# Splitting the last expert block of the last tile into two half blocks, with the schedule and drain of all engines adapted

A Trainium2 kernel in raw Bass, reviewed for correctness before it was run.

## The reference

~~~python
import numpy as np
import jax
import jax.numpy as jnp
def _softmax(x, axis=-1):
    return jax.nn.softmax(x, axis=axis)
def _gelu(x):
    return jax.nn.gelu(x, approximate=True)
def _silu(x):
    return jax.nn.silu(x)
def _sigmoid(x):
    return jax.nn.sigmoid(x)
def _layernorm(x, axis=-1, eps=1e-05):
    m = jnp.mean(x, axis=axis, keepdims=True)
    v = jnp.var(x, axis=axis, keepdims=True)
    return (x - m) / jnp.sqrt(v + eps)
def _scatter_add(tgt, idx, src, axis=0):
    return tgt.at[idx].add(src)
def _segment_sum(src, seg, n):
    return jax.ops.segment_sum(src, seg, n)
kernel_name = 'mk_early_fusion_d1_tok_img768_r4_19c204'
def setup_inputs(seed: int=0):
    np.random.seed(seed)
    _w = jnp.asarray
    def _rec_inputs():
        import jax
        import jax.numpy as jnp
        _rk = jax.random.key(seed)
        x = -0.000222058 + 0.999998 * jax.random.normal(jax.random.fold_in(_rk, 1), (16, 3, 96, 96), jnp.float32)
        txt = 0.00118357 + 0.999382 * jax.random.normal(jax.random.fold_in(_rk, 2), (16, 77, 192), jnp.float32)
        return (x, txt)
    x, txt = _rec_inputs()
    def _L0_tok_setup():
        import jax, jax.numpy as jnp
        import numpy as np
        B, C, H, W = (32, 3, 128, 128)
        PH, PW = (16, 16)
        EMBED = 192
        PATCH_DIM = C * PH * PW
        key = jax.random.key(seed)
        k1, k2, k3 = jax.random.split(key, 3)
        x = jax.random.normal(k1, (B, C, H, W), dtype=jnp.float32)
        proj_w = jax.random.normal(k2, (EMBED, PATCH_DIM), dtype=jnp.float32) * PATCH_DIM ** (-0.5)
        proj_b = jax.random.normal(k3, (EMBED,), dtype=jnp.float32) * 0.01
        return {'x': x, 'proj_w': proj_w, 'proj_b': proj_b}
    _L0_tok_all = _L0_tok_setup()
    _L0_tok_in = {k: v for k, v in _L0_tok_all.items() if k in ('proj_w', 'proj_b')}
    del _L0_tok_all
    def _L0_attn_setup():
        import jax, jax.numpy as jnp
        import numpy as np
        B, N, C = (32, 577, 192)
        H = 12
        D = C // H
        key = jax.random.key(seed)
        ks = jax.random.split(key, 4)
        x = jax.random.normal(ks[0], (B, N, C), dtype=jnp.float32)
        w_qkv = jax.random.normal(ks[1], (C, 3 * C), dtype=jnp.float32) * C ** (-0.5)
        b_qkv = jnp.zeros((3 * C,), dtype=jnp.float32)
        scale = jnp.ones((H,), dtype=jnp.float32) * D ** (-0.5)
        w_proj = jax.random.normal(ks[2], (C, C), dtype=jnp.float32) * C ** (-0.5)
        b_proj = jnp.zeros((C,), dtype=jnp.float32)
        return {'x': x, 'w_qkv': w_qkv, 'b_qkv': b_qkv, 'scale': scale, 'w_proj': w_proj, 'b_proj': b_proj}
    _L0_attn_all = _L0_attn_setup()
    _L0_attn_in = {k: v for k, v in _L0_attn_all.items() if k in ('w_qkv', 'b_qkv', 'scale', 'w_proj', 'b_proj')}
    del _L0_attn_all
    def _L0_ffn_setup():
        import jax, jax.numpy as jnp
        import numpy as np
        E = 16
        D = 192
        K = D // 2
        SI = 2 * D
        B, N = (8, 1024)
        def _moe_mlp(x, gw, uw, dw):
            return jax.nn.silu(x @ gw) * (x @ uw) @ dw
        key = jax.random.key(seed)
        ks = jax.random.split(key, 20)
        s = lambda fan_in: 1.0 / np.sqrt(fan_in)
        inp = {}
        inp['hidden_states'] = jax.random.normal(ks[0], (B, N, D), jnp.float32)
        inp['posembed'] = jax.random.normal(ks[1], (E, D), jnp.float32)
        inp['pos_w'] = jax.random.uniform(ks[2], (D, D), jnp.float32, -s(D), s(D))
        inp['pos_b'] = jax.random.uniform(ks[3], (D,), jnp.float32, -s(D), s(D))
        inp['gate_w'] = jax.random.uniform(ks[4], (D, D), jnp.float32, -s(D), s(D))
        inp['gate_b'] = jax.random.uniform(ks[5], (D,), jnp.float32, -s(D), s(D))
        inp['eg_w'] = jax.random.uniform(ks[6], (E, K, D), jnp.float32, -s(K), s(K))
        inp['eu_w'] = jax.random.uniform(ks[7], (E, K, D), jnp.float32, -s(K), s(K))
        inp['ed_w'] = jax.random.uniform(ks[8], (E, D, D), jnp.float32, -s(D), s(D))
        inp['sg_w'] = jax.random.uniform(ks[9], (D, SI), jnp.float32, -s(D), s(D))
        inp['su_w'] = jax.random.uniform(ks[10], (D, SI), jnp.float32, -s(D), s(D))
        inp['sd_w'] = jax.random.uniform(ks[11], (SI, D), jnp.float32, -s(SI), s(SI))
        inp['ln_g'] = jnp.ones((D,), jnp.float32)
        inp['ln_b'] = jnp.zeros((D,), jnp.float32)
        inp['m1_w'] = jax.random.uniform(ks[12], (D, D), jnp.float32, -s(D), s(D))
        inp['m1_b'] = jax.random.uniform(ks[13], (D,), jnp.float32, -s(D), s(D))
        inp['m2_w'] = jax.random.uniform(ks[14], (D, D), jnp.float32, -s(D), s(D))
        inp['m2_b'] = jax.random.uniform(ks[15], (D,), jnp.float32, -s(D), s(D))
        return inp
    _L0_ffn_all = _L0_ffn_setup()
    _L0_ffn_in = {k: v for k, v in _L0_ffn_all.items() if k in ('posembed', 'pos_w', 'pos_b', 'gate_w', 'gate_b', 'eg_w', 'eu_w', 'ed_w', 'sg_w', 'su_w', 'sd_w', 'ln_g', 'ln_b', 'm1_w', 'm1_b', 'm2_w', 'm2_b')}
    del _L0_ffn_all
    return {'x': x, 'txt': txt, 'L0_tok_proj_w': _L0_tok_in['proj_w'], 'L0_tok_proj_b': _L0_tok_in['proj_b'], 'L0_attn_w_qkv': _L0_attn_in['w_qkv'], 'L0_attn_b_qkv': _L0_attn_in['b_qkv'], 'L0_attn_scale': _L0_attn_in['scale'], 'L0_attn_w_proj': _L0_attn_in['w_proj'], 'L0_attn_b_proj': _L0_attn_in['b_proj'], 'L0_ffn_posembed': _L0_ffn_in['posembed'], 'L0_ffn_pos_w': _L0_ffn_in['pos_w'], 'L0_ffn_pos_b': _L0_ffn_in['pos_b'], 'L0_ffn_gate_w': _L0_ffn_in['gate_w'], 'L0_ffn_gate_b': _L0_ffn_in['gate_b'], 'L0_ffn_eg_w': _L0_ffn_in['eg_w'], 'L0_ffn_eu_w': _L0_ffn_in['eu_w'], 'L0_ffn_ed_w': _L0_ffn_in['ed_w'], 'L0_ffn_sg_w': _L0_ffn_in['sg_w'], 'L0_ffn_su_w': _L0_ffn_in['su_w'], 'L0_ffn_sd_w': _L0_ffn_in['sd_w'], 'L0_ffn_ln_g': _L0_ffn_in['ln_g'], 'L0_ffn_ln_b': _L0_ffn_in['ln_b'], 'L0_ffn_m1_w': _L0_ffn_in['m1_w'], 'L0_ffn_m1_b': _L0_ffn_in['m1_b'], 'L0_ffn_m2_w': _L0_ffn_in['m2_w'], 'L0_ffn_m2_b': _L0_ffn_in['m2_b']}
def reference(x, txt, L0_tok_proj_w, L0_tok_proj_b, L0_attn_w_qkv, L0_attn_b_qkv, L0_attn_scale, L0_attn_w_proj, L0_attn_b_proj, L0_ffn_posembed, L0_ffn_pos_w, L0_ffn_pos_b, L0_ffn_gate_w, L0_ffn_gate_b, L0_ffn_eg_w, L0_ffn_eu_w, L0_ffn_ed_w, L0_ffn_sg_w, L0_ffn_su_w, L0_ffn_sd_w, L0_ffn_ln_g, L0_ffn_ln_b, L0_ffn_m1_w, L0_ffn_m1_b, L0_ffn_m2_w, L0_ffn_m2_b):
    import jax
    import jax.numpy as jnp
    def _L0_tok_ref(x, proj_w, proj_b):
        import jax, jax.numpy as jnp
        import numpy as np
        B, C, H, W = (32, 3, 128, 128)
        PH, PW = (16, 16)
        EMBED = 192
        PATCH_DIM = C * PH * PW
        b, c, h, w = x.shape
        nh, nw = (h // PH, w // PW)
        patches = x.reshape(b, c, nh, PH, nw, PW)
        patches = patches.transpose(0, 2, 4, 1, 3, 5).reshape(b, nh * nw, c * PH * PW)
        out = jnp.einsum('blp,ep->ble', patches, proj_w) + proj_b
        return out
    def _L0_attn_ref(x, w_qkv, b_qkv, scale, w_proj, b_proj):
        import jax, jax.numpy as jnp
        import numpy as np
        B, N, C = (32, 577, 192)
        H = 12
        D = C // H
        b, n, c = x.shape
        h = scale.shape[0]
        d = c // h
        qkv = (x @ w_qkv + b_qkv).reshape(b, n, 3, h, d)
        q = qkv[:, :, 0]
        k = qkv[:, :, 1]
        v = qkv[:, :, 2]
        attn = jnp.einsum('bihd,bjhd->bhij', q, k) * scale[None, :, None, None]
        if n > 1:
            mask = jnp.zeros((n, n), dtype=bool).at[1:, 1:].set(jnp.eye(n - 1, dtype=bool))
            attn = jnp.where(mask[None, None], -jnp.inf, attn)
        attn = jax.nn.softmax(attn, axis=-1)
        out = jnp.einsum('bhij,bjhd->bihd', attn, v).reshape(b, n, c)
        return out @ w_proj + b_proj
    def _L0_ffn_ref(hidden_states, posembed, pos_w, pos_b, gate_w, gate_b, eg_w, eu_w, ed_w, sg_w, su_w, sd_w, ln_g, ln_b, m1_w, m1_b, m2_w, m2_b):
        import jax, jax.numpy as jnp
        import numpy as np
        E = 16
        D = 192
        K = D // 2
        SI = 2 * D
        B, N = (8, 1024)
        def _moe_mlp(x, gw, uw, dw):
            return jax.nn.silu(x @ gw) * (x @ uw) @ dw
        pe = jax.nn.softmax(posembed @ pos_w + pos_b, axis=-1)
        y = _moe_mlp(hidden_states, sg_w, su_w, sd_w)
        for i in range(E):
            gate_feature = hidden_states * pe[i] @ gate_w + gate_b
            gate_weight, gate_idx = jax.lax.top_k(gate_feature, K)
            gate_weight = jax.nn.softmax(gate_weight, axis=-1)
            gathered = jnp.take_along_axis(hidden_states, gate_idx, axis=-1)
            y = y + _moe_mlp(gathered * gate_weight, eg_w[i], eu_w[i], ed_w[i])
        mu = jnp.mean(y, axis=-1, keepdims=True)
        var = jnp.mean(jnp.square(y - mu), axis=-1, keepdims=True)
        yn = (y - mu) * jax.lax.rsqrt(var + 1e-06) * ln_g + ln_b
        return jax.nn.silu(yn @ m1_w + m1_b) @ m2_w + m2_b
    h = _L0_tok_ref(x, L0_tok_proj_w, L0_tok_proj_b)
    h = jnp.concatenate([h, txt], axis=1)
    h = h + _L0_attn_ref(_layernorm(h, axis=-1), L0_attn_w_qkv, L0_attn_b_qkv, L0_attn_scale, L0_attn_w_proj, L0_attn_b_proj)
    h = h + _L0_ffn_ref(_layernorm(h, axis=-1), L0_ffn_posembed, L0_ffn_pos_w, L0_ffn_pos_b, L0_ffn_gate_w, L0_ffn_gate_b, L0_ffn_eg_w, L0_ffn_eu_w, L0_ffn_ed_w, L0_ffn_sg_w, L0_ffn_su_w, L0_ffn_sd_w, L0_ffn_ln_g, L0_ffn_ln_b, L0_ffn_m1_w, L0_ffn_m1_b, L0_ffn_m2_w, L0_ffn_m2_b)
    return h
_drawn_inputs = setup_inputs
def setup_inputs(seed=0):
    import zlib
    import numpy as np
    out = dict(_drawn_inputs(seed))
    spreads = {'L0_attn_b_qkv': (0.0, 0.1),
     'L0_attn_scale': (0.25, 0.2),
     'L0_attn_b_proj': (0.0, 0.1),
     'L0_ffn_ln_g': (1.0, 0.2),
     'L0_ffn_ln_b': (0.0, 0.449)}
    factors = {'L0_tok_proj_b': 8.0,
     'L0_ffn_posembed': 8.0,
     'L0_ffn_pos_w': 8.0,
     'L0_ffn_pos_b': 22.76,
     'L0_ffn_gate_w': 8.0,
     'L0_ffn_gate_b': 8.0,
     'L0_ffn_eg_w': 8.0,
     'L0_ffn_eu_w': 8.0,
     'L0_ffn_ed_w': 8.0,
     'L0_ffn_m1_b': 4.347}
    for name, (base, spread) in spreads.items():
        noise = np.random.default_rng([zlib.crc32(name.encode()), seed]).standard_normal(out[name].shape)
        drawn = base * np.exp(spread * noise) if base else spread * noise
        out[name] = jnp.asarray(drawn.astype(out[name].dtype))
    for name, factor in factors.items():
        out[name] = (out[name] * factor).astype(out[name].dtype)
    return out
~~~

## The kernel before

This version passed the check below.

Parts that the change does not touch are left out, as marked.

~~~python
from contextlib import ExitStack
import concourse.bass as bass
from concourse import mybir
F32 = mybir.dt.float32
BF16 = mybir.dt.bfloat16
U16 = mybir.dt.uint16
U8 = mybir.dt.uint8
ALU = mybir.AluOpType
ACT = mybir.ActivationFunctionType
AX_X = mybir.AxisListType.X
IMAGES, CHANNELS, SIDE, PATCH = 16, 3, 96, 16
PATCHES = (SIDE // PATCH) ** 2
TEXT = 77
TOK = PATCHES + TEXT
TOKENS = IMAGES * TOK
PDIM = CHANNELS * PATCH * PATCH
PCH = PDIM // 128
D = 192
HALF = D // 2
HEADS, DH = 12, 16
HG = HEADS // 4
EXPERTS = 16
TOP = D // 2
ROUNDS = TOP // 8
SHARED = 2 * D
GRP = 4
BPT = EXPERTS // GRP
COLS = GRP * TOP
TILE = 128
OCT = 16
PER = TILE // OCT
LO, HI = 16, D // 16
TILES = TOKENS // TILE
REST = TOKENS - TILES * TILE
PACK = TILE // REST
BANDS = EXPERTS // PACK
assert REST == OCT and PACK == PER
KINDS = 2 * PER + 1
LOW_P = 32
REST_UNITS = SHARED // D + BANDS
UNITS = EXPERTS + SHARED // D
NEG = -3.0e38
MASKED = -1.0e30
EPS1, EPS2 = 1e-5, 1e-6
def build(nc, patches, txt, w_patch, b_patch, w_qk, scale, w_v, w_o, pos_t, w_pos, w_gate, b_gate, w_shared,
          w_sdown, w_exp, w_down, w_m1, w_m2, cols, ident_in, place_in, code_in, mask_in, out):
    tok_d = nc.dram_tensor("tok_d", [TOKENS, D], F32, kind="Internal").ap()
    norm_d = nc.dram_tensor("norm_d", [TOKENS, D], F32, kind="Internal").ap()
    normt_d = nc.dram_tensor("normt_d", [HALF, 2, TOKENS], F32, kind="Internal").ap()
    digit_d = nc.dram_tensor("digit_d", [2, 2, 2, TILE, COLS], BF16, kind="Internal").ap()
    with ExitStack() as ctx:
        def sb(name, shape, dt=F32):
            return ctx.enter_context(nc.sbuf_tensor(name, shape, dt))
        def sem(name):
            return ctx.enter_context(nc.semaphore(name))
# ... lines 56 to 71 left out
        ps = ctx.enter_context(nc.psum_tensor("ps", [128, 8, 512], F32))
# ... lines 73 to 80 left out
def attention(nc, patches, txt, w_patch, b_patch, w_qk, scale, w_v, w_o, pos_t, w_pos, w_gate, b_gate, mask_in,
              tok_d, norm_d, normt_d, ident, wgate, gatew, pe_col, rows, table, powers, ps, late, late_in, early_consts):
    with ExitStack() as ctx:
        def sb(name, shape, dt=F32):
            return ctx.enter_context(nc.sbuf_tensor(name, shape, dt))
        def sem(name):
            return ctx.enter_context(nc.semaphore(name))
# ... lines 88 to 150 left out
        EMBED_B, Q_B, K_B, SCORE_B, OUT_B, V_B = 0, 1, 2, 3, 6, 7
        early = early_consts + [(wpatch, w_patch), (bpatch, b_patch), (wqk, w_qk), (scl, scale), (wv, w_v), (wo, w_o),
                                (post, pos_t), (wpos, w_pos), (gatew, w_gate), (mask, mask_in), (wgate, b_gate)]
        EARLY = 16 * len(early)
# ... lines 155 to 185 left out
        def _(sp):
# ... lines 187 to 198 left out
            for dst, src in early:
                if dst is scl:
                    sp.dma_start(scl[:], bass.AP(tensor=scale.tensor, offset=0, ap=[[0, 128], [4, HG], [1, 4]])).then_inc(early_in, 16)
                elif dst is wgate:
                    sp.dma_start(wgate[HALF:HALF + 1, 1, :, :],
                                 bass.AP(tensor=b_gate.tensor, offset=0, ap=[[0, 1], [0, EXPERTS], [1, D]])).then_inc(early_in, 16)
                else:
                    sp.dma_start(dst[:], src).then_inc(early_in, 16)
            load_patches(0, 0)
            load_text(0, 0)
            load_patches(1, 1)
            def load_late(k):
                if k == 0:
                    for dst, src in late[2:]:
                        sp.dma_start(dst[:], src).then_inc(late_in, 16)
                if k in (1, IMAGES - 2):
                    dst, src = late[0 if k == 1 else 1]
                    sp.dma_start(dst[:], src).then_inc(late_in, 16)
                if k in (IMAGES - 1, IMAGES):
                    sp.wait_ge(filled, 2)
# ... lines 219 to 221 left out
                    sp.dma_start(dst, bass.AP(tensor=src.tensor, offset=src.offset,
                                              ap=[list(src.ap[0]), [0, dst.shape[1]], [1, COLS]])).then_inc(late_in, 16)
            def slot(k, par, a, b, c):
                if a is not None and among(a + 2):
# ... lines 226 to 316 left out
        def _(dve):
# ... lines 318 to 328 left out
            dve.wait_ge(setup_pe, 1)
            nc.vector.tensor_reduce(pstat[:, 0:1], ps[0:EXPERTS, 0, 0:D], AX_X, ALU.max, negate=True).then_inc(setup_vec, 1)
            dve.wait_ge(setup_act, 3)
            nc.vector.reciprocal(pstat[:, 2:3], pstat[:, 1:2]).then_inc(setup_vec, 1)
            dve.wait_ge(setup_vec, 3)
            nc.vector.tensor_scalar(pe_row[:], pe_row[:], pstat[:, 2:3], None, ALU.mult).then_inc(setup_vec, 1)
            def stats(i, src, bstats, m, counted, var):
# ... lines 336 to 338 left out
                nc.vector.bn_aggr(m[:], bstats[:]).then_inc(var, 1)
            def norm(i, src, m, done, n, dst, ready):
                dve.wait_ge(done, i + 1)
                nc.vector.tensor_scalar(dst[:], src, m[:, 0:1], rstd[:, n:n + 1], ALU.subtract, ALU.mult).then_inc(ready, 1)
            def slot(k, par, a, b, c):
                if a is not None:
# ... lines 345 to 348 left out
                if b is not None:
                    for q in range(HG):
                        dve.wait_ge(scored, HG * b + q + 1)
                        nc.vector.tensor_reduce(nmax[:, 4 * q:4 * q + 4], quad_view(q), AX_X, ALU.max,
                                                negate=True).then_inc(max_ready, 1)
                if c is not None:
                    dve.wait_ge(projected, c + 1)
# ... lines 356 to 395 left out
        def _(pe):
# ... lines 397 to 407 left out
            pe.wait_ge(zeroed, 4)
            def turn(src, bank, at):
                for k in range(2):
                    last = nc.tensor.transpose(ps[0:HALF, bank, at + 128 * k:at + 128 * k + TOK], src[:, HALF * k:HALF * (k + 1)],
# ... lines 412 to 425 left out
            def embed(a, par, steps=range(PCH + 1)):
                for ch in steps:
# ... lines 428 to 434 left out
                    else:
                        nc.tensor.matmul(ps[0:PATCHES, EMBED_B, 0:D], ones[0:1, 0:PATCHES], bpatch[:], start=False,
                                         stop=True).then_inc(embedded, 1)
            def slot(k, par, a, b, c):
                if c is not None:
# ... lines 440 to 443 left out
                if b is not None:
# ... lines 445 to 450 left out
                    for q in range(HG):
                        nc.tensor.matmul(ps[0:TOK, SCORE_B + q, 0:4 * TOK], qt[:, q, :], kz[:, q, :, :], start=False,
                                                stop=True).then_inc(scored, 1)
                if a is not None:
                    pe.wait_ge(normed, a + 1)
# ... lines 456 to 477 left out
                if b is not None:
# ... lines 479 to 481 left out
                    for hd in range(HEADS):
                        last = nc.tensor.matmul(ps[0:TOK, SCORE_B, hd * DH:(hd + 1) * DH], probt[:, hd, :],
                                                v[:, hd * DH:(hd + 1) * DH], start=True, stop=True)
                        if ahead and hd % 2 and 2 + hd // 2 <= PCH:
                            embed(a + 1, 1 - par, [2 + hd // 2])
                    last.then_inc(mixed, 1)
                if a is not None:
                    if later(a):
                        pe.wait_ge(v_ready, a)
                    for k2 in range(2):
                        last = nc.tensor.matmul(ps[0:TOK, V_B, 0:D], xt[:, k2, :], wv[:, k2, :], start=(k2 == 0), stop=(k2 == 1))
                    last.then_inc(v_done, 1)
            embed(0, 0)
            slots(pe, slot)
FINAL_ACT = {1: 0, 3: 1, 6: 2, 9: 3, 14: 4}
FINAL_PE = {5: 0, 8: 1, 13: 2}
FINAL_POOL = {0: 0, 2: 1, 10: 2, 15: 3}
TURN = 2
DOWN_LAG = 3
PREPARE = 8
REST_LIST = [(0, None, 0), (1, None, 1), (2, "band", 0), (3, "band", 1)]
assert len(REST_LIST) == REST_UNITS
MISC_B, LOOK_B, XG_B, GU_B, Y_B, CODE_B = 0, 1, 3, 4, 5, 6
def units_of(m):
    first = [(0, None, 0), (1, None, 1)] if m == 0 else []
    return first + [(2 + GRP * m + j, GRP * m + j, None) for j in range(GRP)]
def unit_spots(m):
    n = len(units_of(m))
    return [3 + 3 * j for j in range(n)] if n == 4 else [2 + 2 * j for j in range(n)]
def gate_spots():
    return {3: (0, 0), 6: (0, 1), 11: (1, 0), 14: (1, 1)}
def experts(nc, sb, sem, tok_d, norm_d, normt_d, digit_d, out, ident, wgate, gatew, pe_col, rows, table, wshared, wsdown, wexp, wdown,
            wm1, wm2, colv, place, powers, codef, ps):
    keys = sb("keys", [TILE, BPT, GRP, D])
    keys_rest = sb("keys_rest", [TILE, BANDS, D])
    vals = sb("vals", [TILE, 2, GRP, TOP])
    idx = sb("idx", [TILE, 2, GRP, TOP], U16)
    digits = sb("digits", [TILE, 2, 2, COLS], U16)
    dcode = sb("dcode", [TILE, 2, 2, 2, COLS], BF16)
    codew = sb("codew", [128, 2, 128], BF16)
    code = sb("code", [TILE, 4, 2, COLS], BF16)
    ntop = sb("ntop", [TILE, 2, GRP])
    esum = sb("esum", [TILE, 2, GRP])
    einv = sb("einv", [TILE, 2, GRP])
    ew = sb("ew", [TILE, 2, GRP, TOP])
    looked_s = sb("looked_s", [TILE, 4, COLS])
    picked = sb("picked", [TILE, 4, COLS])
    xs = sb("xs", [TILE, GRP, TOP])
    xw = sb("xw", [TILE, GRP, TOP])
    xwt = sb("xwt", [TOP, GRP, TILE])
    gu_s = sb("gu_s", [HALF, 2, 2, 2, TILE])
    tanh_s = sb("tanh_s", [HALF, 2, 2, TILE])
# ... lines 534 to 538 left out
    nt_rest = sb("nt_rest", [HALF, 2, REST])
    nt_packed = sb("nt_packed", [HALF + 1, 2, BANDS, PACK, REST])
    hr = sb("hr", [HALF, OCT, LO])
    rest = sb("rest", [HALF, OCT, LO])
# ... lines 543 to 563 left out
    looked, looked_out, picked_ready, placed = sem("looked"), sem("looked_out"), sem("picked_ready"), sem("placed")
    scaled, weighted, x_turned, xwt_ready = sem("scaled"), sem("weighted"), sem("x_turned"), sem("xwt_ready")
    gate_up, activated, half_hidden = sem("gate_up"), sem("activated"), sem("half_hidden")
    hidden, downed, biased = sem("hidden"), sem("downed"), sem("biased")
# ... lines 568 to 573 left out
    out_done = sem("out_done")
    nt_rest_in, packed = sem("nt_rest_in"), sem("packed")
    passed = sem("passed")
    TABLE = 16 * PER
    def steady(eng):
        eng.sem_inc(passed, 1)
    def slots(eng, slot):
        slot(0, 0, False)
        for g in range(3):
            slot(1, g, True)
        with eng.Fori(1, TILES - 1) as t:
            slot(t, 3, True)
            for g in range(3):
                slot(t + 1, g, True)
        slot(TILES - 1, 3, True)
        for g in range(BPT):
            slot(TILES, g, True)
    def is_rest(t):
        return isinstance(t, int) and t == 0
    def last_tile(t):
        return isinstance(t, int) and t == TILES
    def last_block(n):
        return isinstance(n, int) and n == BPT * TILES
    def parity(t, g):
        return 0 if is_rest(t) else (g + 1) % 2
    def block_no(t, g):
        return 0 if is_rest(t) else BPT * (t - 1) + g + 1
    def units_before(t):
        return 0 if is_rest(t) else REST_UNITS + UNITS * (t - 1)
    def pairs_before(t, g):
        return 0 if is_rest(t) else BANDS // 2 + 2 * (BPT * (t - 1) + g)
    def experts_of(n):
        return BANDS if isinstance(n, int) and n == 0 else GRP
    def start(t):
        return TILES * TILE if is_rest(t) else (t - 1) * TILE
    def mlps(t, g):
        m = (g - 1) % BPT
        tm = t if g else t - 1
        if is_rest(tm):
            return tm, REST_LIST, unit_spots(3)
        return tm, units_of(m), unit_spots(m)
    def gates_of(t, g):
        if is_rest(t):
            return {o: (2 + b, pair) for o, (b, pair) in gate_spots().items()}
        if g % 2 == 0 or last_tile(t):
            return {}
        return {o: (g - 1 + b, pair) for o, (b, pair) in gate_spots().items()}
    def gated_before(t, g):
        return pairs_before(t + 1, 0) + (4 if g in (2, 3) and not last_tile(t) else 0)
    with nc.Block() as block:
        @block.sync
        def _(sp):
            def load_tokens(t):
                for j in range(PER):
                    first = start(t) + (0 if is_rest(t) else j * OCT)
                    sp.dma_start(hr[HI * j:HI * (j + 1), :, :],
                                 norm_d[bass.ds(first, OCT), :].rearrange("o (hi lo) -> hi o lo", lo=LO)).then_inc(hr_in, 16)
            def load_gate(t):
                sp.dma_start(nt_gate[0:HALF, :, :], normt_d[:, :, bass.ds(start(t), TILE)]).then_inc(nt_gate_in, 16)
            def load_mlp(t):
                sp.dma_start(nt_mlp[:], normt_d[:, :, bass.ds(start(t), TILE)]).then_inc(nt_mlp_in, 16)
            def build_table(t, part):
                sp.wait_ge(split, t + 1)
                if not is_rest(t):
                    sp.wait_ge(looked, OCT * block_no(t, 0) - OCT // 2 * (1 - part))
                steady(sp)
                octs = slice(OCT // 2 * part, OCT // 2 * (part + 1))
                for j in range(PER):
                    sp.dma_start(table[HI * j:HI * (j + 1), octs, :, LO * j:LO * (j + 1)].rearrange("p o s l -> p (o s) l"),
                                 parts[HI * j:HI * (j + 1), octs].rearrange("p o s l -> p (o s) l")).then_inc(table_in[part], 16)
            sp.dma_start(nt_rest[:], normt_d[:, :, TILES * TILE:TOKENS]).then_inc(nt_rest_in, 16)
            load_tokens(0)
            load_gate(1)
            load_mlp(1)
            sp.dma_start(resid[0:REST, :], tok_d[TILES * TILE:TOKENS, :]).then_inc(resid_in, 16)
            sp.wait_ge(b_ones, 4)
            build_table(0, 0)
            build_table(0, 1)
            load_tokens(1)
            def slot(t, g, mlp):
                n, par = block_no(t, g), parity(t, g)
                if g == 1 and not last_tile(t):
                    sp.wait_ge(gated, pairs_before(t + 1, 0))
                    steady(sp)
                    sp.wait_ge(split, t + 1)
# ... lines 659 to 682 left out
                if g == 3:
                    sp.wait_ge(fin_ready, t)
                    steady(sp)
                    sp.dma_start(resid[:], tok_d[bass.ds(start(t), TILE), :]).then_inc(resid_in, 16)
                    if not last_tile(t):
                        build_table(t + 1, 0)
            slots(sp, slot)
            sp.wait_ge(out_done, 16 * TILES + 16)
        @block.vector
        def _(dve):
# ... lines 693 to 696 left out
            LAST_STEP = 2 * (2 * ROUNDS - 1) + 1
            def close_pair(pair):
                dve.wait_ge(chains[pair], LAST_STEP)
                dve.sem_clear(chains[pair])
            def close_block(n, par):
                many = experts_of(n)
                last = 1 if many > 2 else 0
                dve.wait_ge(chains[last], LAST_STEP)
                nc.vector.tensor_scalar(ntop[:, par, 0:many], vals[:, par, 0:many, 0], -1.0, None, ALU.mult)
                if not (isinstance(n, int) and n < 2):
                    dve.wait_ge(plain, n - 1)
                src = idx[:, par, 0:many].rearrange("p e r -> p (e r)")
                nc.vector.tensor_scalar(digits[:, par, 0, 0:many * TOP], src, 4, None, ALU.logical_shift_right)
                nc.vector.tensor_scalar(digits[:, par, 1, 0:many * TOP], src, LO - 1, None, ALU.bitwise_and).then_inc(ranked, 1)
                dve.sem_clear(chains[last])
            def slot(t, g, mlp):
                n, par = block_no(t, g), parity(t, g)
                many = experts_of(n)
                from_keys = keys_rest if is_rest(t) else keys[:, g]
                for pair in range(many // 2):
                    chain = chains[pair]
                    dve.wait_ge(keys_ready, pairs_before(t, g) + pair + 1)
                    if pair == 0 and not (isinstance(n, int) and n < 2):
                        dve.wait_ge(weights_ready, n - 1)
                    steady(dve)
                    done = 0
                    two = [2 * pair, 2 * pair + 1]
                    for r in range(ROUNDS):
                        at = slice(8 * r, 8 * r + 8)
                        for x, e in enumerate(two):
                            if r:
                                dve.wait_ge(chain, done - 1 + x)
                            nc.vector.max(vals[:, par, e, at], from_keys[:, e, :]).then_inc(chain, 1)
                        done += 2
                        for x, e in enumerate(two):
                            dve.wait_ge(chain, done - 1 + x)
                            found = nc.vector.max_index(idx[:, par, e, at], vals[:, par, e, at], from_keys[:, e, :])
                            if r < ROUNDS - 1:
                                nc.vector.match_replace(from_keys[:, e, :], vals[:, par, e, at], from_keys[:, e, :],
                                                        NEG).then_inc(chain, 1)
                        if r < ROUNDS - 1:
                            done += 2
                        if r == 0 and pair:
                            close_pair(0)
                        if r == 0 and pair == 0 and not (isinstance(n, int) and n < 2):
                            close_block(n - 1, 1 - par)
                    found.then_inc(chain, 1)
                    done += 1
                    assert done == LAST_STEP
                if last_block(n) or is_rest(t):
                    close_block(n, par)
            slots(dve, slot)
        @block.scalar
        def _(act):
            def keys_out(t, g, pair):
                act.wait_ge(gated, pairs_before(t, g) + pair + 1)
                nc.scalar.activation(keys_rest[:] if is_rest(t) else keys[:, g, 2 * pair:2 * pair + 2, :],
                                     ps[:, MISC_B, 0:2 * D].rearrange("p (e f) -> p e f", e=2),
                                     ACT.Copy).then_inc(keys_ready, 1)
            def turned_out(n):
                many = experts_of(n)
                act.wait_ge(x_turned, n + 1)
                nc.scalar.activation(xwt[:, 0:many], ps[0:TOP, MISC_B, 0:many * TILE].rearrange("p (e j) -> p e j", e=many),
                                     ACT.Copy).then_inc(xwt_ready, 1)
            def prepare(n, par):
                act.wait_ge(ranked, n + 1)
                if not isinstance(n, int) or n >= 2:
                    act.wait_ge(digits_out, 16 * n - 16)
                w = experts_of(n) * TOP
                nc.scalar.activation(dcode[:, par, :, 1, 0:w], digits[:, par, :, 0:w], ACT.Copy).then_inc(plain, 1)
            def exponentials(n, par, e):
                if e == 0 and (not isinstance(n, int) or n >= 2):
                    act.wait_ge(weighted, n - 1)
                ins = nc.scalar.activation(ew[:, par, e, :], vals[:, par, e, :], ACT.Exp, bias=ntop[:, par, e:e + 1],
                                           accum_out=esum[:, par, e:e + 1])
                if e == experts_of(n) - 1:
                    ins.then_inc(weights_ready, 1)
            def code_out(n, o, first):
                act.wait_ge(code_done, OCT * n + o + 1)
                if not first or o >= 4:
                    act.wait_ge(picked_ready, OCT * n + o - 3)
                w = experts_of(n) * TOP
                nc.scalar.activation(code[:, o % 4, :, 0:w], ps[:, CODE_B:CODE_B + 2, 0:w], ACT.Relu).then_inc(code_ready, 1)
            def slot(t, g, mlp):
                n, par = block_no(t, g), parity(t, g)
                tm, units, spots = mlps(t, g) if mlp else (None, [], [])
                gates = gates_of(t, g)
                for o in range(OCT):
                    act.wait_ge(looked, OCT * n + o + 1)
                    if mlp or o >= 4:
                        act.wait_ge(picked_ready, OCT * n + o - 3)
                    w = experts_of(n) * TOP
                    nc.scalar.activation(looked_s[:, o % 4, 0:w], ps[:, LOOK_B + o % 2, 0:w], ACT.Copy).then_inc(looked_out, 1)
                    if o + 2 < OCT:
                        code_out(n, o + 2, not mlp)
                    if o == TURN and mlp:
                        turned_out(n - 1)
                    if o == PREPARE and not last_block(n):
                        prepare(n + 1, 1 - par)
                    if o > PREPARE and o - PREPARE <= GRP and not last_block(n):
                        exponentials(n + 1, 1 - par, o - PREPARE - 1)
                    if o in gates:
                        keys_out(t + 1, *gates[o])
                    for (u, e, half), spot in zip(units, spots):
                        if spot == o:
                            activate(tm, u, e)
                    if g == 2 and o in FINAL_ACT:
                        final(t - 1, FINAL_ACT[o])
                if not last_block(n):
                    code_out(n + 1, 0, False)
                    code_out(n + 1, 1, False)
                scale_out(n, par)
                if mlp and g == 0:
                    y_taken(tm)
            def activate(tm, u, e):
                width = REST if is_rest(tm) and e is None else TILE
                act.wait_ge(gate_up, units_before(tm) + u + 1)
                if u >= 2 or not is_rest(tm):
                    act.wait_ge(hidden, units_before(tm) + u - 1)
                gu = ps[0:HALF, GU_B, :].rearrange("p (a c j) -> p a c j", a=2, c=2)
# ... lines 817 to 824 left out
            def scale_out(n, par):
                act.wait_ge(placed, OCT * n + OCT)
                act.wait_ge(inverted, n + 1)
                if not isinstance(n, int) or n >= 1:
                    act.wait_ge(weighted, n)
                for e in range(experts_of(n)):
                    ins = nc.scalar.activation(xs[:, e, :], ps[:, XG_B, e * TOP:(e + 1) * TOP], ACT.Copy,
                                               scale=einv[:, par, e:e + 1])
# ... lines 833 to 838 left out
            def final(t, step):
# ... lines 840 to 860 left out
                if step == 4:
                    act.wait_ge(m2_done, t + 1)
                    if not (isinstance(t, int) and t == 0):
                        act.wait_ge(fin_ready, t)
                    nc.scalar.activation(m2s[:], ps[:, MISC_B, 0:D], ACT.Copy, scale=0.5).then_inc(m2_out, 1)
            nc.scalar.activation(codew[:], codef[:], ACT.Copy).then_inc(b_codew, 1)
            keys_out(0, 0, 0)
            for g in range(2):
                for pair in range(2):
                    keys_out(1, g, pair)
            prepare(0, 0)
            for e in range(BANDS):
                exponentials(0, 0, e)
            code_out(0, 0, True)
            code_out(0, 1, True)
            slots(act, slot)
            turned_out(BPT * TILES)
            for u, e, half in units_of(BPT - 1):
                activate(TILES, u, e)
            y_taken(TILES)
            for step in range(5):
                final(TILES, step)
        @block.gpsimd
        def _(pool):
            def split_part(t, step):
                if step == 0:
                    pool.wait_ge(hr_in, 16 * PER * t + 16 * PER)
                    if not (isinstance(t, int) and t == 0):
                        for half_in in table_in:
                            pool.wait_ge(half_in, TABLE * t)
                    steady(pool)
                    nc.gpsimd.tensor_copy(parts[:, :, 0, :], hr[:]).then_inc(rounded, 1)
                if step == 1:
# ... lines 894 to 902 left out
            def hide(tm, u, e):
                width = REST if is_rest(tm) and e is None else TILE
                before = units_before(tm) + u
                pool.wait_ge(activated, before + 1)
                if u >= 2 or not is_rest(tm):
                    pool.wait_ge(downed, before - 1)
                w = slice(0, width)
# ... lines 910 to 928 left out
            def slot(t, g, mlp):
# ... lines 930 to 951 left out
                if mlp:
                    pool.wait_ge(x_turned, n)
                e = slice(0, experts_of(n))
                nc.gpsimd.tensor_tensor(xw[:, e], xs[:, e], ew[:, par, e], ALU.mult).then_inc(weighted, 1)
            def final(t, step):
# ... lines 957 to 973 left out
                if step == 3:
                    pool.wait_ge(m2_out, t + 1)
                    pool.wait_ge(resid_in, 16 * t + 16)
                    if not (isinstance(t, int) and t == 0):
                        pool.wait_ge(out_done, 16 * t)
                    r = slice(0, REST if is_rest(t) else TILE)
                    nc.gpsimd.tensor_tensor(fin[r], m2s[r], resid[r], ALU.add).then_inc(fin_ready, 1)
                    pool.wait_ge(fin_ready, t + 1)
                    rows_out = REST if is_rest(t) else TILE
                    pool.dma_start(out[bass.ds(start(t), rows_out), :], fin[0:rows_out, :]).then_inc(out_done, 16)
            pack()
            for step in range(4):
                split_part(0, step)
            square(0, 0)
            slots(pool, slot)
            for u, e, half in units_of(BPT - 1):
                hide(TILES, u, e)
            for step in range(4):
                final(TILES, step)
        @block.tensor
        def _(pe):
            def gate(t, g, pair):
                pe.wait_ge(keys_ready, pairs_before(t, g) + pair)
                for k in range(2):
                    ins = nc.tensor.matmul(ps[:, MISC_B, 0:2 * D], nt_gate[0:HALF + k, k, :],
                                           wgate[0:HALF + k, k, GRP * g + 2 * pair:GRP * g + 2 * pair + 2, :],
                                           start=(k == 0), stop=(k == 1))
                ins.then_inc(gated, 1)
            def gate_rest():
                pe.wait_ge(packed, 2)
                for band in range(BANDS):
                    for k in range(2):
                        ins = nc.tensor.matmul(ps[:, MISC_B, band * D:(band + 1) * D], nt_packed[0:HALF + k, k, band],
                                               gatew[0:HALF + k, k, :], start=(k == 0), stop=(k == 1))
                ins.then_inc(gated, 1)
            def make_code(n, par, o, first):
                if not (first and o == 0):
                    pe.wait_ge(code_ready, OCT * n + o)
                w = slice(0, experts_of(n) * TOP)
                for a in range(2):
                    ins = nc.tensor.matmul(ps[:, CODE_B + a, w], codew[:, a, :], rows[:, par, o, w],
                                           start=True, stop=True)
                ins.then_inc(code_done, 1)
            def first_codes(n, par, o):
                if o == 0:
                    pe.wait_ge(rows_in, 32 * n + 32)
                make_code(n, par, o, isinstance(n, int) and n == 0)
            def look(n, o, first):
                w = slice(0, experts_of(n) * TOP)
                pe.wait_ge(code_ready, OCT * n + o + 1)
                if not (first and o < 2):
# ... lines 1025 to 1029 left out
            def put(n, o, first):
                if o == 0 and not first:
                    pe.wait_ge(scaled, n)
                pe.wait_ge(picked_ready, OCT * n + o + 1)
                w = slice(0, experts_of(n) * TOP)
                nc.tensor.matmul(ps[:, XG_B, w], place[:, OCT - 1 - o:OCT - 1 - o + TILE], picked[:, o % 4, w],
                                 start=(o == 0), stop=(o == OCT - 1)).then_inc(placed, 1)
            def turn_x(n, t, g):
                pe.wait_ge(keys_ready, gated_before(t, g))
                if g == 3:
                    pe.wait_ge(m2_out, t)
                pe.wait_ge(weighted, n + 1)
                for e in range(experts_of(n)):
                    ins = nc.tensor.transpose(ps[0:TOP, MISC_B, e * TILE:(e + 1) * TILE], xw[:, e, :], ident[:])
                ins.then_inc(x_turned, 1)
            def up(tm, u, e, half):
                rest = is_rest(tm)
                if e is None and half == 0 and not rest:
                    pe.wait_ge(nt_mlp_in, 16 * tm)
                if e == "band":
                    pe.wait_ge(xwt_ready, 1)
                elif e is not None and (e % GRP == 0):
                    pe.wait_ge(xwt_ready, block_no(tm, e // GRP) + 1)
                if u or not rest:
                    pe.wait_ge(activated, units_before(tm) + u)
                for a in range(2):
                    for c in range(2):
                        wide = REST if rest and e is None else TILE
                        dst = ps[0:HALF, GU_B, (2 * a + c) * TILE:(2 * a + c) * TILE + wide]
                        if e is None:
                            for k in range(2):
                                ins = nc.tensor.matmul(dst, wshared[:, k, 2 * a + half, c * HALF:(c + 1) * HALF],
                                                       (nt_rest if rest else nt_mlp)[:, k, :], start=(k == 0), stop=(k == 1))
                        elif e == "band":
                            for x in range(PACK):
                                own = slice(x * REST, (x + 1) * REST)
                                ins = nc.tensor.matmul(dst[:, own],
                                                       wexp[:, half * PACK + x, a * D + c * HALF:a * D + (c + 1) * HALF],
                                                       xwt[:, half, own], start=True, stop=True)
                        else:
                            at = a * D + c * HALF
                            ins = nc.tensor.matmul(dst, wexp[:, e, at:at + HALF], xwt[:, e % GRP, :], start=True, stop=True)
                ins.then_inc(gate_up, 1)
            def down(tm, u, e, half):
                rest = is_rest(tm)
                if u == 0 and not rest:
                    pe.wait_ge(y_out, tm)
                pe.wait_ge(hidden, units_before(tm) + u + 1)
                last_u = (REST_UNITS if rest else UNITS) - 1
                many = PACK if e == "band" else 1
                for x in range(many):
                    for c in range(2):
                        if e is None:
                            w = wsdown[:, 2 * half + c, :]
                        else:
                            w = wdown[:, half * PACK + x if rest else e, c, :]
                        own = slice(x * REST, (x + 1) * REST) if rest else slice(0, TILE)
                        ins = nc.tensor.matmul(ps[0:REST if rest else TILE, Y_B, 0:D], hid[:, u % 2, c, own], w,
# ... lines 1088 to 1108 left out
            def slot(t, g, mlp):
# ... lines 1110 to 1114 left out
                for o in range(OCT):
# ... lines 1116 to 1124 left out
                    if o in gates:
                        gb, pair = gates[o]
                        if gb == g - 1 and pair == 0 and mlp:
                            pe.wait_ge(xwt_ready, n)
                        gate(t + 1, gb, pair)
                    for (u, e, half), spot in zip(units, spots):
                        if spot == o:
                            up(tm, u, e, half)
                        if spot + DOWN_LAG == o:
                            down(tm, u, e, half)
                    if g == 2 and o in FINAL_PE:
                        final(t - 1, FINAL_PE[o])
                more = not last_block(n)
                if more:
                    first_codes(n + 1, 1 - par, 0)
# ... lines 1140 to 1142 left out
                    first_codes(n + 1, 1 - par, 1)
                put(n, OCT - 1, False)
                for (u, e, half), spot in zip(units, spots):
                    if spot + DOWN_LAG >= OCT:
                        down(tm, u, e, half)
            pe.wait_ge(b_ones, 4)
            pe.wait_ge(b_codew, 1)
            gate_rest()
            pe.wait_ge(nt_gate_in, 16)
            for g in range(2):
                for pair in range(2):
                    gate(1, g, pair)
            first_codes(0, 0, 0)
            first_codes(0, 0, 1)
            slots(pe, slot)
            turn_x(BPT * TILES, TILES, 3)
            last_units = units_of(BPT - 1)
            for j, unit in enumerate(last_units):
                up(TILES, *unit)
                if j:
                    down(TILES, *last_units[j - 1])
            down(TILES, *last_units[-1])
            for step in range(3):
                final(TILES, step)
def kernel(**inputs):
    import numpy as np
    import concourse.bacc as _bacc
    from concourse import mybir as _mybir
    from concourse.bass_utils import run_bass_kernel_spmd as _run
    g = {k: np.asarray(v) for k, v in inputs.items()}
    f32 = np.float32
    def halves(w, b=None, rows=None):
# ... lines 1175 to 1218 left out
    for name, a in arrays.items():
        a = np.ascontiguousarray(a)
        maps[f"in_{name}"] = a
        args[name] = nc.dram_tensor(f"in_{name}", a.shape, _mybir.dt.from_np(a.dtype), kind="ExternalInput").ap()
    out = nc.dram_tensor("out_0", (TOKENS, D), F32, kind="ExternalOutput").ap()
# ... lines 1224 to 1227 left out
~~~

## The change

The final block of four experts leaves a long tail: its top-k must finish before lookup, transpose and expert MLPs can start. The change cuts that block into two blocks of two experts, numbered `LAST - 1` and `LAST`, so that the first half's MLPs overlap the second half's lookup. An extra slot `g == BPT` is added for the last tile, with its own keys slice, pair count, unit list and expert count. The drain after the slots then handles only the last two experts.

~~~diff
--- before.py
+++ after.py
@@ -497,15 +497,18 @@
 FINAL_PE = {5: 0, 8: 1, 13: 2}
 FINAL_POOL = {0: 0, 2: 1, 10: 2, 15: 3}
 TURN = 2
 DOWN_LAG = 3
+LAST = BPT * TILES + 1
 PREPARE = 8
 REST_LIST = [(0, None, 0), (1, None, 1), (2, "band", 0), (3, "band", 1)]
 assert len(REST_LIST) == REST_UNITS
 MISC_B, LOOK_B, XG_B, GU_B, Y_B, CODE_B = 0, 1, 3, 4, 5, 6
 def units_of(m):
     first = [(0, None, 0), (1, None, 1)] if m == 0 else []
     return first + [(2 + GRP * m + j, GRP * m + j, None) for j in range(GRP)]
+def half_units(part):
+    return [(2 + EXPERTS - 4 + j, EXPERTS - 4 + j, None) for j in range(2 * part, 2 * part + 2)]
 def unit_spots(m):
     n = len(units_of(m))
     return [3 + 3 * j for j in range(n)] if n == 4 else [2 + 2 * j for j in range(n)]
 def gate_spots():
@@ -585,29 +588,35 @@
             slot(t, 3, True)
             for g in range(3):
                 slot(t + 1, g, True)
         slot(TILES - 1, 3, True)
-        for g in range(BPT):
+        for g in range(BPT + 1):
             slot(TILES, g, True)
     def is_rest(t):
         return isinstance(t, int) and t == 0
     def last_tile(t):
         return isinstance(t, int) and t == TILES
     def last_block(n):
-        return isinstance(n, int) and n == BPT * TILES
+        return isinstance(n, int) and n == LAST
+    def halved(n):
+        return isinstance(n, int) and n >= LAST - 1
     def parity(t, g):
         return 0 if is_rest(t) else (g + 1) % 2
     def block_no(t, g):
         return 0 if is_rest(t) else BPT * (t - 1) + g + 1
     def units_before(t):
         return 0 if is_rest(t) else REST_UNITS + UNITS * (t - 1)
     def pairs_before(t, g):
+        if g == BPT:
+            return pairs_before(t, g - 1) + 1
         return 0 if is_rest(t) else BANDS // 2 + 2 * (BPT * (t - 1) + g)
     def experts_of(n):
-        return BANDS if isinstance(n, int) and n == 0 else GRP
+        return BANDS if isinstance(n, int) and n == 0 else GRP // 2 if halved(n) else GRP
     def start(t):
         return TILES * TILE if is_rest(t) else (t - 1) * TILE
     def mlps(t, g):
+        if g == BPT:
+            return t, half_units(0), [3, 8]
         m = (g - 1) % BPT
         tm = t if g else t - 1
         if is_rest(tm):
             return tm, REST_LIST, unit_spots(3)
@@ -711,9 +720,9 @@
                 dve.sem_clear(chains[last])
             def slot(t, g, mlp):
                 n, par = block_no(t, g), parity(t, g)
                 many = experts_of(n)
-                from_keys = keys_rest if is_rest(t) else keys[:, g]
+                from_keys = keys_rest if is_rest(t) else keys[:, BPT - 1, 2:4] if g == BPT else keys[:, g]
                 for pair in range(many // 2):
                     chain = chains[pair]
                     dve.wait_ge(keys_ready, pairs_before(t, g) + pair + 1)
                     if pair == 0 and not (isinstance(n, int) and n < 2):
@@ -792,9 +801,9 @@
                     if o == TURN and mlp:
                         turned_out(n - 1)
                     if o == PREPARE and not last_block(n):
                         prepare(n + 1, 1 - par)
-                    if o > PREPARE and o - PREPARE <= GRP and not last_block(n):
+                    if o > PREPARE and not last_block(n) and o - PREPARE <= experts_of(n + 1):
                         exponentials(n + 1, 1 - par, o - PREPARE - 1)
                     if o in gates:
                         keys_out(t + 1, *gates[o])
                     for (u, e, half), spot in zip(units, spots):
@@ -873,10 +882,10 @@
                 exponentials(0, 0, e)
             code_out(0, 0, True)
             code_out(0, 1, True)
             slots(act, slot)
-            turned_out(BPT * TILES)
-            for u, e, half in units_of(BPT - 1):
+            turned_out(LAST)
+            for u, e, half in half_units(1):
                 activate(TILES, u, e)
             y_taken(TILES)
             for step in range(5):
                 final(TILES, step)
@@ -985,9 +994,9 @@
             for step in range(4):
                 split_part(0, step)
             square(0, 0)
             slots(pool, slot)
-            for u, e, half in units_of(BPT - 1):
+            for u, e, half in half_units(1):
                 hide(TILES, u, e)
             for step in range(4):
                 final(TILES, step)
         @block.tensor
@@ -1047,8 +1056,10 @@
                 if e is None and half == 0 and not rest:
                     pe.wait_ge(nt_mlp_in, 16 * tm)
                 if e == "band":
                     pe.wait_ge(xwt_ready, 1)
+                elif e == EXPERTS - 2 and last_tile(tm):
+                    pe.wait_ge(xwt_ready, LAST + 1)
                 elif e is not None and (e % GRP == 0):
                     pe.wait_ge(xwt_ready, block_no(tm, e // GRP) + 1)
                 if u or not rest:
                     pe.wait_ge(activated, units_before(tm) + u)
@@ -1067,9 +1078,9 @@
                                                        wexp[:, half * PACK + x, a * D + c * HALF:a * D + (c + 1) * HALF],
                                                        xwt[:, half, own], start=True, stop=True)
                         else:
                             at = a * D + c * HALF
-                            ins = nc.tensor.matmul(dst, wexp[:, e, at:at + HALF], xwt[:, e % GRP, :], start=True, stop=True)
+                            ins = nc.tensor.matmul(dst, wexp[:, e, at:at + HALF], xwt[:, e % (GRP // 2 if last_tile(tm) and e >= EXPERTS - GRP else GRP), :], start=True, stop=True)
                 ins.then_inc(gate_up, 1)
             def down(tm, u, e, half):
                 rest = is_rest(tm)
                 if u == 0 and not rest:
@@ -1154,10 +1165,10 @@
                     gate(1, g, pair)
             first_codes(0, 0, 0)
             first_codes(0, 0, 1)
             slots(pe, slot)
-            turn_x(BPT * TILES, TILES, 3)
-            last_units = units_of(BPT - 1)
+            turn_x(LAST, TILES, BPT)
+            last_units = half_units(1)
             for j, unit in enumerate(last_units):
                 up(TILES, *unit)
                 if j:
                     down(TILES, *last_units[j - 1])
~~~

## The check

The check is the build for the chip, then a run in the instruction-level simulator with its race detector on. The run must end, and the outputs must be finite and agree with the reference within bounds. The ways it can end:

A. it passes
B. a data race: two accesses to the same memory (SBUF, PSUM or DRAM) that nothing orders, a PSUM bank conflict among them
C. a semaphore race: a wait that different increments can meet, or an increment or clear that is not ordered with a wait and can change what the wait sees
D. deadlock or hang: instructions wait on each other for ever, whether the build finds the cycle, the simulator stops, or the run times out
E. NaN or inf turns up in an output or on the way
F. wrong values: finite, but they differ from the reference by more than the check allows
G. a read of memory that was never written or still holds another tile's data, or an access out of bounds
H. the build refuses the kernel: no space, an operand or instruction that the hardware rules do not allow, or a check of the builder such as low-precision accumulation
I. the chip stops the program with an error

## The review, before the run

**Numbers.** TOKENS = 1808, TILES = 14, REST = 16, BANDS = 2, ROUNDS = 12. LAST = 57, so block 56 (g = 3) and block 57 (g = 4) each hold two experts. LAST_STEP = 2·23 + 1 = 47.

**Checked and found safe**
- Keys: `pairs_before(14, 3)` is 111, so block 56 waits for `keys_ready` ≥ 112. `pairs_before(14, 4)` is 112, so block 57 waits for 113, which is the total 1 + 14·8. `keys[:, BPT - 1, 2:4]` is the slice that pair 1 wrote.
- Parity: block 56 uses 0 and block 57 uses 1. Block 57's wait `weights_ready` ≥ 56 covers the exponentials of block 55, the last readers of `vals` parity 1.
- Units: `half_units(0)` gives units 14 and 15 (experts 12 and 13). `half_units(1)` gives 16 and 17 (experts 14 and 15). Tile totals stay at 18, so `gate_up`, `activated`, `hidden` and `downed` keep their counts.
- `xwt`: expert 12 waits for `xwt_ready` ≥ 57 and expert 14 for `LAST + 1` = 58. The index `e % 2` gives slots 0 and 1. The second turn follows the ups of experts 12 and 13 in PE order, and ACT overwrites `xwt` only after `x_turned` reaches 58.
- Spots 3 and 8 with DOWN_LAG 3 put the downs at 6 and 11, inside the slot and after TURN = 2.
- `exponentials` is bounded by `experts_of(n + 1)`, so slot 55 issues two for block 56.
- `gates_of` is empty on the last tile. `gated_before(14, 4)` is 113, which is reached. `turn_x` with g = 4 skips the `m2_out` wait, but the g = 3 slot has already made it.
- The omitted SP, Pool and PE lines already handle a two-expert block at n = 0.

**The place of least trust: `chains[0]` on VectorE**

A four-expert block runs pair 0 on `chains[0]` and pair 1 on `chains[1]`. `close_pair(0)` clears the first during pair 1. `close_block` clears the second during round 0 of the next block, which is then using `chains[0]`. The two semaphores alternate.

A two-expert block uses only `chains[0]`, and `last = 1 if many > 2 else 0` selects it for closing too. The rest block is safe because `if last_block(n) or is_rest(t): close_block(n, par)` closes it at once. Block 56 is neither, so it ends with `chains[0]` at 47 and uncleared.

Block 57 then starts with `chain = chains[0]` and `done = 0`. Its two `max` instructions push the count towards 49. `dve.wait_ge(chain, done - 1 + x)` asks for 1 and then 2, and block 56's old increments already meet both. So `max_index` reads `vals[:, 1, e, 0:8]`, and so does `match_replace`, with nothing ordering those reads after the `max` that writes them. Same-engine order does not help: the Trainium skill's VectorE page says that a read after a write on VectorE needs a semaphore even with the drain.

Next, round 0 calls `close_block(56, 0)`. Its wait for 47 passes, and `sem_clear(chains[0])` can erase up to four increments of block 57. That clear is not ordered after those increments.

Round 1 waits for `chain` ≥ 3. If all four increments were erased, the count is 0 and VectorE stops for ever. `ranked` for block 57 is then never signalled and ACT stalls in `prepare(57)`.

One mistake therefore has three faces in program order: an unordered read of `vals`, a clear that races with increments, and a hang. A detector that credits a wait only with the increments needed for its threshold reports the `vals` access first. One that credits every earlier increment would let it through to the clear or the hang.

Numerics and shapes raise no separate concern.

A 4%, B 38%, C 24%, D 30%, E 0%, F 2%, G 1%, H 1%, I 0%

Forecast: B

## The result

The version failed with a data race.

~~~text
RaceCondition: Single-core race (core 0)
READ(vals) without proper synchronization with prior op WRITE(vals) which is DVE instruction #8358, but this READ is only synchronized with DVE instructions through #8355.
Prior Instruction I-5175 : DVE Max out=[dt.float32@vals_set+384:[[768, 128], [1, 8]]] in=[dt.float32@keys_set+2688:[[3072, 128], [1, 192]]]  update:S[chain_first]++1
Current Instruction I-5178 : DVE MaxIndex wait:S[chain_first]>=1 out=[dt.uint16@idx_set+384:[[768, 128], [1, 8]]] in=[dt.float32@vals_set+384:[[768, 128], [1, 8]], dt.float32@keys_set+2688:[[3072, 128], [1, 192]]] 
~~~

## The repair

A later version passed the same check. Against the failing version:

~~~diff
--- before.py
+++ after.py
@@ -703,33 +703,33 @@
             nc.vector.memset(st1[HALF:HALF + 1, :, :], 2.0).then_inc(b_ones, 1)
             nc.vector.memset(nt_packed[HALF:HALF + 1], 1.0).then_inc(b_ones, 1)
             nc.vector.memset(ps[:, Y_B, 0:D], 0.0).then_inc(b_ones, 1)
             LAST_STEP = 2 * (2 * ROUNDS - 1) + 1
             def close_pair(pair):
                 dve.wait_ge(chains[pair], LAST_STEP)
                 dve.sem_clear(chains[pair])
             def close_block(n, par):
                 many = experts_of(n)
-                last = 1 if many > 2 else 0
+                last = 1 if many > 2 or last_block(n) else 0
                 dve.wait_ge(chains[last], LAST_STEP)
                 nc.vector.tensor_scalar(ntop[:, par, 0:many], vals[:, par, 0:many, 0], -1.0, None, ALU.mult)
                 if not (isinstance(n, int) and n < 2):
                     dve.wait_ge(plain, n - 1)
                 src = idx[:, par, 0:many].rearrange("p e r -> p (e r)")
                 nc.vector.tensor_scalar(digits[:, par, 0, 0:many * TOP], src, 4, None, ALU.logical_shift_right)
                 nc.vector.tensor_scalar(digits[:, par, 1, 0:many * TOP], src, LO - 1, None, ALU.bitwise_and).then_inc(ranked, 1)
                 dve.sem_clear(chains[last])
             def slot(t, g, mlp):
                 n, par = block_no(t, g), parity(t, g)
                 many = experts_of(n)
                 from_keys = keys_rest if is_rest(t) else keys[:, BPT - 1, 2:4] if g == BPT else keys[:, g]
                 for pair in range(many // 2):
-                    chain = chains[pair]
+                    chain = chains[1 if last_block(n) else pair]
                     dve.wait_ge(keys_ready, pairs_before(t, g) + pair + 1)
                     if pair == 0 and not (isinstance(n, int) and n < 2):
                         dve.wait_ge(weights_ready, n - 1)
                     steady(dve)
                     done = 0
                     two = [2 * pair, 2 * pair + 1]
                     for r in range(ROUNDS):
                         at = slice(8 * r, 8 * r + 8)
                         for x, e in enumerate(two):
~~~

## Which parts matter

Each of these was run through the same check:

- only the part of the repair at lines 712 to 712 (from `last = 1 if many > 2 else 0`) of the failing version: failed with a data race, as before
- only the part of the repair at lines 726 to 726 (from `chain = chains[pair]`) of the failing version: deadlocked ("DeadlockException: Deadlock detected! / simulate(): machine quiescent with 17 timeline(s) still parked — deadlock: /   core 0 I-12270: parked on DeviceAcquire { device: Engine { engine: PE, component: WAIT_STAGE }, role: OTHER, parts: DeviceParts { mask: 65535, mode: 0 } }")

## Why

**Where the message points.** `vals` has 768 floats per partition, laid out as [2, 4, 96], so `vals_set+384` is parity 1, expert slot 0. `keys` has 3072 floats per partition, and 2688 = 3·768 + 2·192, which is `keys[:, 3, 2]`. That is the first expert of `keys[:, BPT - 1, 2:4]`, so the pair belongs to block 57 (`g == BPT`). The slice `[1, 8]` at offset 384 is round 0.

The prior instruction is `nc.vector.max(vals[:, par, e, at], ...)`. The reader is the `max_index` that follows. Its `wait:S[chain_first]>=1` is `dve.wait_ge(chain, done - 1 + x)` with `done = 2` and `x = 0`.

**How it arises.** A chain semaphore counts 24 `max`, 22 `match_replace` and one final increment, 47 in all, which is `LAST_STEP`. Thresholds inside a pair are absolute, so they mean something only if the semaphore starts at zero.

With four-expert blocks this holds. `chains[0]` is cleared by `close_pair(0)` during pair 1. `chains[1]` is cleared by `close_block` during round 0 of the next block, which is then using `chains[0]`.

The change makes block 56 a two-expert block. It runs only pair 0, on `chains[0]`, and it is neither `last_block` nor the rest block, so it is not closed in its own slot. Block 57 also takes `chain = chains[pair]` = `chains[0]`, before `close_block(56, 0)` runs at the end of its round 0. Block 56's increments already meet the wait for 1, so it proves nothing about block 57's own `max`. That is the unordered read reported.

Further on, `sem_clear(chains[0])` for block 56 would also hit block 57's increments. The run stopped before that point.

**The repair.** Two lines are needed together.
- `chain = chains[1 if last_block(n) else pair]` moves block 57 to `chains[1]`. That semaphore is at zero, because `close_block(55)` waited for 47 on it and cleared it in round 0 of block 56. The waits for 1 and 2 can then be met only by block 57's increments. `close_block(56, 0)` now clears `chains[0]` while nothing else uses it.
- `last = 1 if many > 2 or last_block(n) else 0` makes `close_block(57)` wait for and clear that same semaphore.

The runs of parts agree. The `last` line alone leaves block 57 on `chains[0]`, and it raced as before.

The `chain` line alone deadlocked. By reading, VectorE first runs `close_block(56, 0)`, which clears `chains[0]`. It later reaches `close_block(57)`, which with `many` = 2 waits for 47 on `chains[0]`. Every remaining increment has gone to `chains[1]`, so nothing can satisfy the wait. The printed message names a parked PE, not this wait, so this link is read from the code.

The repair cures the fault rather than silencing the check, since it restores the alternation on which the absolute thresholds depend.

**Not settled.** The runs do not show whether the failing version, past this report, would have met a report on the clear or a hang. Closing block 56 at once, as the rest block is closed, and dropping its close from round 0 of block 57 (which would otherwise wait for 47 again) should by reading be another way out; not run.

## On a chip

Probably harmful, not run. By the code, the clear for block 56 can erase increments of block 57 that round 1 then waits for (`chain` ≥ 3), which would hang VectorE. The reported stale read itself is less certain: the Trainium skill's VectorE page says a same-engine read after a write is unsafe without a semaphore, but also that one intervening VectorE instruction removed the effect in its measurements, and here the second `max` stands between.

## The review in hindsight

The review forecast B and named the exact access: block 57's `max_index` reading `vals[:, 1, e, 0:8]` behind a wait that block 56 had already met. The deciding step was to ask which semaphore each pair uses and who clears it: "Block 56 is neither, so it ends with `chains[0]` at 47 and uncleared." Comparing the rest block, which closes itself at once, with block 56, which does not, showed why the same two-expert path is safe at the start and unsafe at the end.

One argument was incomplete. "Same-engine order does not help" cites the VectorE page but leaves out that page's remark that one intervening VectorE instruction removed the stale read. The code issues both `max` instructions before the first `max_index`, so there is one. That weakens the claim about the chip, not the forecast, since the checker asks for a proof by semaphore.

The review also left the choice between race, clear and hang rather open, although it had put the three in program order and the read comes first.

## What to carry to other kernels

When a semaphore is reused with absolute thresholds, every use must start from zero: list each use, its final count and its clear, and check that the clear is ordered after the last increment and wait of the old use and before the first increment of the next. A change that shortens a block or drops one of its parts can break an alternation between two semaphores, so retrace which one consecutive blocks use. A path proven at one end of a loop may depend on a special close there. When a stage moves to another semaphore, move its increments, its inner waits, its closing wait and its clear together; moving the increments and inner waits without the closing wait and clear deadlocked here.
